# A change to a kernel

A Trainium2 kernel in raw Bass. Each change is traced through the code before it is run; then its result is given, and at the end why.

## The inputs

From the reference program:

~~~python
kernel_name = 'mk_vit_tower_cls_d1_tok_img1024_r4_c891e0'
~~~

The reference program's inputs, by name, type and shape:

~~~text
x: float32 [8, 3, 128, 128]
cls_tok: float32 [1, 1, 256]
L0_tok_W: float32 [768, 256]
L0_attn_Wq: float32 [256, 256]
L0_attn_bq: float32 [256]
L0_attn_Wk: float32 [256, 256]
L0_attn_bk: float32 [256]
L0_attn_Wv: float32 [256, 256]
L0_attn_bv: float32 [256]
L0_attn_Wpos: float32 [256, 256]
L0_attn_Wf: float32 [256, 256]
L0_attn_bf: float32 [256]
L0_attn_u: float32 [16, 16]
L0_attn_v: float32 [16, 16]
L0_attn_gamma: float32 [256]
L0_attn_beta: float32 [256]
L0_ffn_gate_w: float32 [256, 8]
L0_ffn_w1: float32 [8, 256, 512]
L0_ffn_b1: float32 [8, 512]
L0_ffn_w2: float32 [8, 512, 256]
L0_ffn_b2: float32 [8, 256]
L0_ffn_ln_g: float32 [8, 256]
L0_ffn_ln_b: float32 [8, 256]
~~~

## The kernel

This version passes the check below. Parts that the changes do not touch are left out, as marked.

~~~python
from contextlib import ExitStack
import concourse.bass as bass
from concourse import mybir
F32 = mybir.dt.float32
F32R = mybir.dt.float32r
U32 = mybir.dt.uint32
ALU = mybir.AluOpType
ACT = mybir.ActivationFunctionType
AX = mybir.AxisListType.X
P = 128
B = 8
NP = 64
S = NP + 1
D = 256
DC = D // P
H = 16
HD = D // H
QH = 4
NQ = H // QH
T = B * NP // P
FP = 3 * 16 * 16
KP = FP // P
E = 8
F = 2 * D
FC = F // P
HALF = B + T // 2 * P
NT = 2 * HALF
EPS = 1e-5
EPS_FFN = 1e-6
QC = QH * S
def column(n):
    return 0 if n == T else B + (n - 2) * P if n >= 2 else HALF + B + n * P
def constants():
    import numpy as np
    at, parts, n = {}, [], 0
    def put(name, a):
        nonlocal n
        a = np.asarray(a, np.float32)
        full = np.zeros((P, a.shape[1]), np.float32)
        full[:a.shape[0]] = a
        at[name] = (n, n + a.shape[1])
        n += a.shape[1]
        parts.append(full)
# ... lines 44 to 52 left out
    put("head", np.concatenate([p[:, None] // HD + 8 * g == np.arange(H)[None] for g in range(DC)], 1))
    put("parity", p[:, None] // NP == (np.arange(D)[None] // HD) % 2)
    put("image", p[:, None] // H == np.arange(B)[None])
    put("headof", p[:, None] % H == np.arange(H)[None])
    put("headrow", np.arange(H)[:, None] == np.arange(D)[None] // HD)
    put("iota", np.broadcast_to(np.arange(E), (P, E)))
    put("e", np.full((P, T + 1), np.e))
    put("zero", np.zeros((P, DC * B)))
# ... lines 61 to 66 left out
PARAMS = ["bq", "bk", "bv", "u", "v", "gamma", "beta"]
def build(nc, consts, params, xp, cls_tok, tok_w, wq, wk, wv, wpos, wf, bf, gate_w, w1, b1t, w2, b2,
          ln_g, ln_b, out, at):
    with ExitStack() as ctx:
        def sb(name, shape, dt=F32):
            return ctx.enter_context(nc.sbuf_tensor(name, shape, dt))
        def sem(name):
            return ctx.enter_context(nc.semaphore(name))
        C = sb("C", [P, consts.shape[1]])
        def const(name, rows=P):
            return C[0:rows, at[name][0]:at[name][1]]
        ident = const("ident")
        PAR = sb("PAR", [P, len(PARAMS) * DC])
        def par(name, g):
            k = PARAMS.index(name) * DC + g
            return PAR[:, k:k + 1]
# ... lines 83 to 104 left out
        rstd = sb("rstd", [P, T + 1])
        xnT = sb("xnT", [P, 2, DC, 2, 2, NP])
        xnT_cls = sb("xnT_cls", [P, DC, B])
        quT = sb("quT", [P, DC, T * P])
# ... lines 109 to 113 left out
        p_quad = sb("p_quad", [P, DC, QH, S])
        z_cls = sb("z_cls", [P, DC, B, H])
        z_last = sb("z_last", [P, DC, B, H])
        z_next = sb("z_next", [P, DC, B, H])
# ... lines 118 to 121 left out
        e_cls = sb("e_cls", [P, S])
        p_cls = sb("p_cls", [P, 2, NP])
        e_cls0 = sb("e_cls0", [P, B])
        outT = sb("outT", [P, DC, B, NP])
        outT_cls = sb("outT_cls", [P, DC, B])
        small = sb("small", [P, 8])
# ... lines 128 to 171 left out
        acc_cls = sb("acc_cls", [B, D])
        kq_n, pt_n, em_n, sc_n = B * DC * QC, B * (H // 2) * S, (S + 1) * H, H * S
        with nc.sbuf_tensor("arena", [P, kq_n + pt_n + 2 * (em_n + 2 * sc_n + H * NP)], F32) as arena:
            o = 0
            k_quad = arena[:, o:o + kq_n].rearrange("p (b g q s) -> p b g q s", b=B, g=DC, q=QH)
            o += kq_n
            probT = arena[:, o:o + pt_n].rearrange("p (b h s) -> p b h s", b=B, s=S)
            o += pt_n
            emb = arena[:, o:o + 2 * em_n].rearrange("p (n m h) -> p n m h", n=2, h=H)
            o += 2 * em_n
            shifted = arena[:, o:o + 2 * sc_n].rearrange("p (n j h) -> p n j h", n=2, h=H)
            o += 2 * sc_n
            score = arena[:, o:o + 2 * sc_n].rearrange("p (n h j) -> p n h j", n=2, h=H)
            o += 2 * sc_n
            prob = arena[:, o:o + 2 * H * NP].rearrange("p (n h j) -> p n h j", n=2, h=H)
        hid = sb("hid", [P, FC, NT])
        HIGH = T * P + B
        hid_lh = sb("hid_lh", [P, 2, FC, HIGH + NT], F32R)
        g_rows = sb("g_rows", [P, E, D])
        acc = sb("acc", [P, T, D])
        b2_rows = sb("b2_rows", [P, E, D])
        psum = ctx.enter_context(nc.psum_tensor("psum", [P, 8, 512], F32))
        scratch = nc.dram_tensor("shift_scratch", [T * P * (S + 1) * H], F32, kind="Internal")
        s_const, s_par, s_cls = sem("s_const"), sem("s_par"), sem("s_cls")
        s_wtok = [sem(f"s_wtok{i}") for i in range(2)]
        s_xp = [sem(f"s_xp{t}") for t in range(T)]
        s_wqk, s_wv, s_wp, s_wf, s_bf = (sem(f"s_{x}") for x in ("wqk", "wv", "wp", "wf", "bf"))
        s_gw, s_b1, s_b2, s_g, s_lnb, s_clsrows = (sem(f"s_{x}") for x in ("gw", "b1", "b2", "g", "lnb", "clsrows"))
        s_w1raw = [sem(f"s_w1raw{i}") for i in range(2)]
        s_w2raw = [sem(f"s_w2raw{i}") for i in range(2)]
        names = """
            zeros bias2 hps hsb hbf var1 rstd1 xn tz xnT pos_ps p_sb p_quad qps q_ev vps v_ev kps k_ev
            k_quad z_cls cls_qk cls_v q0_ev k0_ev v0_ev z_spread emb_ps emb_a emb_v emb_out shift_in
            ac_ps added maxed subbed exped summed recip normed clsac_ps cls_max cls_exp cls_norm
            tables pad cls_bd cls_sub e0 tcls_ps tcls_ev te_ps te_ev te0_ps te0_ev pv_ps pv_ev wf_ps h2 h2cls wfcls_ps
            var2 rstd2 xt tx_ps tx_h tx_l gw_split gate_ps gate_sb tops diff dexp wE wET_ps wET wcol_ps
            wsel lnb_ps acc0
            w1h w1l w2h w2l hid_ps gelu hsplit o_ps r negm sq escale xb scaled p2
            gateT_ps gateT cls_row o_cls x_cls last_bias last_y last_g last_acc
            cls_var cls_rs y_cls clsout_ps clsout out vchain gchain
        """.split()
        sems = {n: sem("s_" + n) for n in names}
        block = ctx.enter_context(nc.Block())
        @block.sync
        def _(sp):
            sp.dma_start(xp_sb[:, 0, :], xp[0]).then_inc(s_xp[0], 16)
            for k in (0, KP // 2):
                sp.dma_start(w_tok[:, k:k + KP // 2, :],
                             tok_w[k * P:(k + KP // 2) * P, :].rearrange("(k p) n -> p k n", p=P))\
                    .then_inc(s_wtok[k // (KP // 2)], 16)
            for t in range(1, T):
                sp.dma_start(xp_sb[:, t, :], xp[t]).then_inc(s_xp[t], 16)
            sp.dma_start(w_v[:, :, :], wv.rearrange("(k p) n -> p k n", p=P)).then_inc(s_wv, 16)
            sp.dma_start(bf_rows[:, :], bf.rearrange("(o d) -> o d", o=1).broadcast_to([P, D])).then_inc(s_bf, 16)
            for e in range(2):
                sp.dma_start(w1_raw[:, e, :].rearrange("p (k n) -> p k n", k=DC),
                             w1[e].rearrange("(k p) n -> p k n", p=P)).then_inc(s_w1raw[e], 16)
                sp.dma_start(w2_raw[:, e, :].rearrange("p (k n) -> p k n", k=FC),
                             w2[e].rearrange("(k p) n -> p k n", p=P)).then_inc(s_w2raw[e], 16)
            sp.dma_start(w_f[:, :, :], wf.rearrange("(k p) n -> p k n", p=P)).then_inc(s_wf, 16)
            sp.dma_start(w_gate[:, :, :], gate_w.rearrange("(k p) n -> p k n", p=P)).then_inc(s_gw, 16)
            sp.dma_start(b1_cols[:, :, :], b1t).then_inc(s_b1, 16)
            sp.dma_start(lnb_rows[:, :], ln_b).then_inc(s_lnb, 16)
            for dst, src in ((b2_cls, b2), (g_cls, ln_g), (lnb_cls, ln_b)):
                for e in range(E):
                    sp.dma_start(dst[e * B:(e + 1) * B, :], src[e:e + 1, :].broadcast_to([B, D]))\
                        .then_inc(s_clsrows, 16)
            for t in range(T):
                sp.wait_ge(sems["emb_a"], 2 * (t + 1))
                sp.wait_ge(sems["emb_v"], 2 * (t + 1))
                sp.dma_start(bass.AP(scratch, t * P * em_n, [[em_n, P], [1, em_n]]),
                             emb[:, t % 2, :, :].rearrange("p m h -> p (m h)")).then_inc(sems["emb_out"], 16)
                sp.wait_ge(sems["emb_out"], 16 * (t + 1))
                if t >= 2:
                    sp.wait_ge(sems["added"], t - 1)
                for i in range(2):
                    src = bass.AP(scratch, (t * P + i * NP) * em_n + (S - 1) * H, [[S * H, NP], [1, S * H]])
                    sp.dma_start(shifted[i * NP:(i + 1) * NP, t % 2, :, :].rearrange("p j h -> p (j h)"), src)\
                        .then_inc(sems["shift_in"], 16)
            sp.wait_ge(sems["wf_ps"], T + 1)
            sp.dma_start(b2_rows[:, :, :], b2.rearrange("(o e) d -> o e d", o=1).broadcast_to([P, E, D]))\
                .then_inc(s_b2, 16)
            sp.dma_start(g_rows[:, :, :], ln_g.rearrange("(o e) d -> o e d", o=1).broadcast_to([P, E, D]))\
                .then_inc(s_g, 16)
            def load_w1(e, p, n):
                sp.wait_ge(sems["w1h"], e - 1)
                sp.wait_ge(sems["w1l"], e - 1)
                sp.dma_start(w1_raw[:, p, :].rearrange("p (k n) -> p k n", k=DC),
                             w1[bass.ds(e, 1)].rearrange("o (k p) n -> p (o k) n", p=P)).then_inc(s_w1raw[p], 16)
            def load_w2(e, p, n):
                sp.wait_ge(sems["w2h"], e - 1)
                sp.wait_ge(sems["w2l"], e - 1)
                sp.dma_start(w2_raw[:, p, :].rearrange("p (k n) -> p k n", k=FC),
                             w2[bass.ds(e, 1)].rearrange("o (k p) n -> p (o k) n", p=P)).then_inc(s_w2raw[p], 16)
            with sp.Fori(0, (E - 2) // 2) as i:
                for p in range(2):
                    load_w1(2 * i + 2 + p, p, i)
                    load_w2(2 * i + 2 + p, p, i)
            for e in range(E):
                sp.wait_ge(sems["cls_row"], e + 1)
                for part in range(2):
                    sp.dma_start(o_cls[e * B:(e + 1) * B, part, :], cls_rows[part * B:(part + 1) * B, e, :])\
                        .then_inc(sems["o_cls"], 16)
            for t in range(2):
                sp.wait_ge(sems["p2"], T * (E - 2) + 2 + t + 1)
                for i in range(2):
                    sp.dma_start(out[2 * t + i, 1:S, :], acc[i * NP:(i + 1) * NP, t, :]).then_inc(sems["out"], 16)
            sp.wait_ge(sems["clsout"], 1)
            sp.dma_start(out[:, 0, :], acc_cls[:, :]).then_inc(sems["out"], 16)
            sp.wait_ge(sems["out"], 16 * (2 * T + 1))
        def keys(pool, t, quad):
            pool.wait_ge(sems["k_ev"], 2 * (t + 1))
            if t == 0:
                pool.wait_ge(sems["k0_ev"], DC)
            for b in (2 * t, 2 * t + 1):
                for g in range(DC):
                    nc.gpsimd.tensor_tensor(k_quad[:, b, g, :, :],
                                            kT[:, g, b, :].unsqueeze(1).to_broadcast([P, QH, S]),
                                            quad.to_broadcast([P, QH, S]), ALU.mult)\
                        .then_inc(sems["k_quad"], 1)
        def split_w1(eng, e, p, landed):
            eng.wait_ge(s_w1raw[p], landed)
            eng.wait_ge(sems["w1h"], e + 1)
            nc.gpsimd.tensor_tensor(w1_l[:, p, :], w1_raw[:, p, :], w1_h[:, p, :].bitcast(F32), ALU.subtract)\
                .then_inc(sems["w1l"], 1)
        def split_w2(eng, e, p, landed):
            eng.wait_ge(s_w2raw[p], landed)
            eng.wait_ge(sems["w2h"], e + 1)
            nc.gpsimd.tensor_tensor(w2_l[:, p, :], w2_raw[:, p, :], w2_h[:, p, :].bitcast(F32), ALU.subtract)\
                .then_inc(sems["w2l"], 1)
        def w1_high(act, e, p, landed):
            act.wait_ge(s_w1raw[p], landed)
            if not isinstance(e, int) or e >= 2:
                act.wait_ge(sems["hid_ps"], FC * (e - 1))
                act.wait_ge(sems["w1l"], e - 1)
            nc.scalar.activation(w1_h[:, p, :], w1_raw[:, p, :], ACT.Copy).then_inc(sems["w1h"], 1)
        def w2_high(act, e, p, landed):
            act.wait_ge(s_w2raw[p], landed)
            if not isinstance(e, int) or e >= 2:
                act.wait_ge(sems["o_ps"], (T + 1) * (e - 1))
                act.wait_ge(sems["w2l"], e - 1)
            nc.scalar.activation(w2_h[:, p, :], w2_raw[:, p, :], ACT.Copy).then_inc(sems["w2h"], 1)
        def tx_high(act, n):
            rows = P if n < T else B
            c0 = column(n)
            act.wait_ge(sems["tx_ps"], n + 1)
            nc.scalar.activation(xT_h[:, :, c0:c0 + rows],
                                 psum[:, 4 + n % 2, 0:DC * rows].rearrange("p (k n) -> p k n", k=DC), ACT.Copy)\
                .then_inc(sems["tx_h"], 1)
        @block.gpsimd
        def _(pool):
            chain = [0]
            def link(ins):
                chain[0] += 1
                ins.then_inc(sems["gchain"], 1)
                pool.wait_ge(sems["gchain"], chain[0])
            nc.gpsimd.memset(emb[:, :, 0, :], 0.0).then_inc(sems["zeros"], 1)
            nc.gpsimd.memset(gate[:, T, :], 0.0).then_inc(sems["zeros"], 1)
            pool.wait_ge(s_const, 16)
            def rsqrt(col, rows, n, signal, src, dst):
                nc.gpsimd.tensor_tensor(dst, src, C[0:rows, at["power"][0]:at["power"][0] + n], ALU.pow)\
                    .then_inc(sems[signal], 1)
            def normalise(t):
                pool.wait_ge(sems["recip"], t + 1)
                if t >= 2:
                    pool.wait_ge(sems["te_ps"], 2 * (t - 1))
                    pool.wait_ge(sems["te0_ps"], t - 1)
                nc.gpsimd.tensor_tensor(prob[:, t % 2, :, :], score[:, t % 2, :, 1:S],
                                        ri[:, t % 2, :].unsqueeze(2).to_broadcast([P, H, NP]), ALU.mult)\
                    .then_inc(sems["normed"], 1)
                nc.gpsimd.tensor_tensor(prob0[:, t % 2, :], score[:, t % 2, :, 0], ri[:, t % 2, :], ALU.mult)\
                    .then_inc(sems["normed"], 1)
# ... lines 344 to 360 left out
            def rstd2(n):
                pool.wait_ge(sems["var2"], n + 1)
                rsqrt(n, P, 1, "rstd2", var[:, n:n + 1], rstd[:, n:n + 1])
# ... lines 364 to 374 left out
            def plus_b2(e, p):
                if not isinstance(e, int) or e >= 2:
                    pool.wait_ge(sems["r"], T * (e - 1))
                nc.gpsimd.tensor_tensor(xb[:, p, :, :], xn[:, :, :],
                                        b2_rows[:, bass.ds(e, 1), :].to_broadcast([P, T, D]), ALU.add)\
                    .then_inc(sems["xb"], 1)
            def scale_of(e, p, t0=0, n=T, done=0):
                pool.wait_ge(sems["sq"], T * e + t0 + n)
                ts = slice(t0, t0 + n)
                nc.gpsimd.tensor_tensor(e_var[:, p, ts], sq_sum[:, p, ts], const("eps")[:, ts], ALU.add)\
                    .then_inc(sems["escale"], 1)
                pool.wait_ge(sems["escale"], 3 * e + done + 1)
                nc.gpsimd.tensor_tensor(e_rstd[:, p, ts], e_var[:, p, ts],
                                        C[:, at["power"][0]:at["power"][0] + n], ALU.pow)\
                    .then_inc(sems["escale"], 1)
                pool.wait_ge(sems["escale"], 3 * e + done + 2)
                nc.gpsimd.tensor_tensor(e_scale[:, p, ts], e_rstd[:, p, ts], wE_of(e)[:, ts], ALU.mult)\
                    .then_inc(sems["escale"], 1)
            def wE_of(e):
                return wE_d[:, 0:T, bass.ds(e, 1)].rearrange("p t o -> p (t o)")
            pool.wait_ge(s_b2, 16)
            pool.wait_ge(sems["xt"], T + 1)
# ... lines 397 to 400 left out
            def slot(e, p, k):
                if not isinstance(e, int) or e + 1 < E:
                    split_w2(pool, e + 1, 1 - p, 16 * (k + 1 + p))
                if not isinstance(e, int) or e + 2 < E:
                    split_w1(pool, e + 2, p, 16 * (k + 2))
                if not isinstance(e, int) or e + 1 < E:
                    plus_b2(e + 1, 1 - p)
                scale_of(e, p)
# ... lines 409 to 414 left out
            def bias_of(e, i, t0):
                p = e % 2
                pool.wait_ge(sems["negm"], T * (e + 1))
                pool.wait_ge(sems["escale"], 3 * (e + 1) + 3 * i)
                nc.gpsimd.tensor_tensor(last_bias[:, i, t0:T], neg_mean[:, p, t0:T], e_scale[:, p, t0:T], ALU.mult)\
                    .then_inc(sems["last_bias"], 1)
            def add_tile(e, t, y, n):
                pool.wait_ge(sems["last_y"], n + 1)
                nc.gpsimd.tensor_tensor(y, y, g_rows[:, e, :], ALU.mult).then_inc(sems["last_g"], 1)
                pool.wait_ge(sems["last_g"], n + 1)
                if e == E - 2:
                    pool.wait_ge(sems["p2"], T * (E - 3) + t + 1)
                else:
                    pool.wait_ge(sems["last_acc"], 2)
                nc.gpsimd.tensor_tensor(acc[:, t, :], acc[:, t, :], y, ALU.add).then_inc(sems["last_acc"], 1)
            bias_of(E - 2, 0, 2)
            for t in range(2, T):
# ... lines 432 to 442 left out
        def _(act):
            act.dma_start(PAR[:, :], params).then_inc(s_par, 16)
            act.dma_start(h_cls[:, :], cls_tok.rearrange("a b d -> (a b) d").broadcast_to([B, D])).then_inc(s_cls, 16)
            act.dma_start(C[:, :], consts).then_inc(s_const, 16)
            act.dma_start(w_p[:, :, :], wpos.rearrange("(k p) n -> p k n", p=P)).then_inc(s_wp, 16)
# ... lines 448 to 450 left out
            def norm_turned(n):
                act.wait_ge(sems["tz"], n + 2)
                if n >= 2:
                    act.wait_ge(sems["vps"], n - 1)
                for k in range(DC):
                    nc.scalar.activation(xnT[:, n % 2, k, :, :, :],
                                         psum[:, 4 + n % 2, k * P:(k + 1) * P]
                                         .rearrange("p (i s) -> p i s", i=2).unsqueeze(2)
                                         .to_broadcast([P, 2, 2, NP]), ACT.Identity, scale=par("gamma", k), bias=par("beta", k))\
                        .then_inc(sems["xnT"], 1)
            def exponential(t):
                act.wait_ge(sems["subbed"], t + 1)
                nc.scalar.activation(score[:, t % 2, :, :], score[:, t % 2, :, :], ACT.Exp,
                                     scale=1.0 / float(D) ** 0.5).then_inc(sems["exped"], 1)
# ... lines 465 to 475 left out
            for n in range(T):
                act.wait_ge(sems["qps"], n + 1)
                for g in range(DC):
                    q_ps = psum[:, 6, g * P:(g + 1) * P]
                    for dst, bias in ((quT, bqu), (qvT, bqv)):
                        nc.scalar.activation(dst[:, g, n * P:(n + 1) * P], q_ps, ACT.Identity,
                                             bias=bias[:, g:g + 1]).then_inc(sems["q_ev"], 1)
                if n + 1 < T:
# ... lines 484 to 488 left out
                if n >= 2:
                    act.wait_ge(sems["emb_out"], 16 * (n - 1))
                for q in range(2):
                    act.wait_ge(sems["emb_ps"], NQ * n + q + 1)
                    nc.scalar.activation(emb[:, n % 2, 1:S + 1, q * QH:(q + 1) * QH].rearrange("p m h -> p h m"),
                                         psum[:, q, 0:QC].rearrange("p (h m) -> p h m", h=QH), ACT.Copy)\
                        .then_inc(sems["emb_a"], 1)
            def turned(t):
                for half in range(2):
                    act.wait_ge(sems["te_ps"], 2 * t + half + 1)
                    for i in range(2):
                        nc.scalar.activation(probT[:, 2 * t + i, 4 * half:4 * half + 4, 1:S],
                                             psum[:, 4 + half, :].rearrange("p (h i s) -> p h i s", h=4, i=2)[:, :, i, :],
                                             ACT.Copy).then_inc(sems["te_ev"], 1)
            def key0_turned(t):
                act.wait_ge(sems["te0_ps"], t + 1)
                nc.scalar.activation(probT_cls[:, 2 * t:2 * t + 2, 1:S],
                                     psum[0:H, 7, 3 * P:4 * P].rearrange("p (i s) -> p i s", i=2), ACT.Copy)\
                    .then_inc(sems["te0_ev"], 1)
# ... lines 508 to 545 left out
            def hidden(e, p, m):
                act.wait_ge(sems["hid_ps"], FC * e + m + 1)
                if not isinstance(e, int) or e >= 1:
                    act.wait_ge(sems["hsplit"], 2 * (FC * (e - 1) + m + 1))
                if not isinstance(e, int) or e >= 2:
                    act.wait_ge(sems["o_ps"], (T + 1) * (e - 1))
                for dst in (hid[:, m, :], hid_lh[:, p, m, HIGH:HIGH + NT]):
                    nc.scalar.activation(dst.rearrange("p (a n) -> p a n", a=2),
                                         psum[:, 2 * (m % 2):2 * (m % 2) + 2, 0:HALF], ACT.Gelu,
                                         bias=b1_cols[:, bass.ds(e, 1), m]).then_inc(sems["gelu"], 1)
            def square(e, p, t):
                act.wait_ge(sems["negm"], T * e + t + 1)
                if not isinstance(e, int) or T * e + t > 1:
                    act.wait_ge(sems["sq"], T * e + t - 1)
                nc.scalar.activation(sq_junk[t % 2], res[:, p, t, :], ACT.Square, bias=neg_mean[:, p, t:t + 1],
                                     accum_out=sq_sum[:, p, t:t + 1]).then_inc(sems["sq"], 1)
            for m in range(FC):
                hidden(0, 0, m)
            def cls_row(e):
                act.wait_ge(sems["o_ps"], (T + 1) * e + (1 if isinstance(e, int) and e == E - 1 else T + 1))
                nc.scalar.activation(cls_rows[:, bass.ds(e, 1), :].rearrange("p o d -> p (o d)"),
                                     psum[0:2 * B, 7 if isinstance(e, int) and e == E - 1 else 6, 0:D], ACT.Copy)\
                    .then_inc(sems["cls_row"], 1)
            def slot(e, p, k):
                for m in range(FC):
                    hidden(e + 1, 1 - p, m)
                    if m == 0 and (not isinstance(e, int) or e >= 1):
                        cls_row(e - 1)
                    if m >= 1:
                        square(e, p, m - 1)
                    if m == 0:
                        w2_high(act, e + 1, 1 - p, 16 * (k + 1 + p))
                    if m == 1 and (not isinstance(e, int) or e + 2 < E):
                        w1_high(act, e + 2, p, 16 * (k + 2))
                square(e, p, FC - 1)
            slot(0, 0, 0)
            with act.Fori(0, 2) as i:
                slot(2 * i + 1, 1, i)
                slot(2 * i + 2, 0, i + 1)
            for e in range(5, E - 1):
                slot(e, e % 2, e // 2)
            def last_tile(e, i, t, y):
                p = e % 2
                act.wait_ge(sems["last_bias"], i + 1)
                nc.scalar.activation(y, res[:, p, t, :], ACT.Identity, scale=e_scale[:, p, t:t + 1],
                                     bias=last_bias[:, i, t:t + 1]).then_inc(sems["last_y"], 1)
            cls_row(E - 2)
            cls_row(E - 1)
            for t in range(2, T):
                last_tile(E - 2, 0, t, last_y[0][:, t, :])
            for t in range(T):
                square(E - 1, (E - 1) % 2, t)
            last_tile(E - 1, 1, T - 1, last_y[1][:, 0, :])
            for t in (T - 1, T - 2):
                if t == T - 1:
                    act.wait_ge(sems["last_acc"], 3)
                else:
                    act.wait_ge(sems["p2"], T * (E - 2) + 2 + t + 1)
                for i in range(2):
                    act.dma_start(out[2 * t + i, 1:S, :], acc[i * NP:(i + 1) * NP, t, :]).then_inc(sems["out"], 16)
        @block.vector
        def _(dve):
            chain = [0]
            def link(ins):
                chain[0] += 1
                ins.then_inc(sems["vchain"], 1)
                dve.wait_ge(sems["vchain"], chain[0])
            def norm1(x, rows, n):
                link(nc.vector.bn_stats(stats[0:rows, n, :], x))
                link(nc.vector.bn_aggr(mv[0:rows, n, :], stats[0:rows, n, :]))
                nc.vector.tensor_scalar(var[0:rows, n:n + 1], mv[0:rows, n, 1:2], 1.0 + EPS, EPS * EPS,
                                        ALU.mult, ALU.add).then_inc(sems["var1"], 1)
            def scale1(x, dst, rows, n, count):
                dve.wait_ge(sems["rstd1"], count)
                nc.vector.tensor_scalar(dst, x, mv[0:rows, n, 0:1], rstd[0:rows, n:n + 1], ALU.subtract, ALU.mult)\
                    .then_inc(sems["xn"], 1)
            dve.wait_ge(s_cls, 16)
            norm1(h_cls[:, :], B, T)
            dve.wait_ge(s_par, 16)
            nc.vector.tensor_tensor(bqu[:, :], PAR[:, 0:DC], PAR[:, 3 * DC:4 * DC], ALU.add).then_inc(sems["bias2"], 1)
            nc.vector.tensor_tensor(bqv[:, :], PAR[:, 0:DC], PAR[:, 4 * DC:5 * DC], ALU.add).then_inc(sems["bias2"], 1)
            scale1(h_cls[:, :], xn_cls[:, :], B, T, 1)
            def scores(t):
                p = t % 2
                dve.wait_ge(sems["ac_ps"], t + 1)
                dve.wait_ge(sems["shift_in"], 32 * (t + 1))
                if t >= 2:
                    dve.wait_ge(sems["normed"], 2 * (t - 1))
                nc.vector.tensor_tensor(score[:, p, :, :].rearrange("p (q h) j -> p q h j", q=NQ),
                                        psum[:, 0:NQ, 0:QC].rearrange("p q (h j) -> p q h j", h=QH),
                                        shifted[:, p, :, :].rearrange("p j (q h) -> p q h j", q=NQ), ALU.add)\
                    .then_inc(sems["added"], 1)
            def less_maximum(t):
                p = t % 2
                dve.wait_ge(sems["added"], t + 1)
                nc.vector.tensor_reduce(mx[:, p, :], score[:, p, :, :], AX, ALU.max).then_inc(sems["maxed"], 1)
                dve.wait_ge(sems["maxed"], t + 1)
                nc.vector.tensor_tensor(score[:, p, :, :], score[:, p, :, :],
                                        mx[:, p, :].unsqueeze(2).to_broadcast([P, H, S]), ALU.subtract)\
                    .then_inc(sems["subbed"], 1)
            def sums(t):
                p = t % 2
                dve.wait_ge(sems["exped"], t + 1)
                nc.vector.tensor_reduce(rs[:, p, :], score[:, p, :, :], AX, ALU.add).then_inc(sems["summed"], 1)
                dve.wait_ge(sems["summed"], t + 1)
                nc.vector.reciprocal(ri[:, p, :], rs[:, p, :]).then_inc(sems["recip"], 1)
            def tile_norm(t):
                dve.wait_ge(sems["hsb"], t + 1)
                norm1(h_tok[:, t, :], P, t)
            def tile_scale(t):
                scale1(h_tok[:, t, :], xn[:, t, :], P, t, t + 2)
            def spread_next():
                dve.wait_ge(sems["q_ev"], 4 * T)
                for g in range(DC):
                    first = qvT[:, g, :].rearrange("p (b n) -> p b n", b=B)[:, :, 0:1]
                    nc.vector.tensor_tensor(z_next[:, g, :, :],
                                            const("head")[:, g * H:(g + 1) * H].unsqueeze(1).to_broadcast([P, B, H]),
                                            first.to_broadcast([P, B, H]), ALU.mult).then_inc(sems["z_spread"], 1)
            tile_norm(0)
            tile_norm(1)
# ... lines 666 to 676 left out
            dve.wait_ge(sems["bias2"], 2)
            dve.wait_ge(sems["cls_qk"], 1)
            cq = psum[:, 6, 0:4 * B].rearrange("p (c g b) -> p c g b", c=2, g=DC)
            for g in range(DC):
                nc.vector.tensor_scalar(q0u[:, g, :], cq[:, 0, g, :], bqu[:, g:g + 1], None, ALU.add)\
                    .then_inc(sems["q0_ev"], 1)
                nc.vector.tensor_scalar(q0v[:, g, :], cq[:, 0, g, :], bqv[:, g:g + 1], None, ALU.add)\
                    .then_inc(sems["q0_ev"], 1)
                nc.vector.tensor_scalar(kT[:, g, :, 0], cq[:, 1, g, :], par("bk", g), None, ALU.add)\
                    .then_inc(sems["k0_ev"], 1)
            dve.wait_ge(sems["cls_v"], 1)
            nc.vector.tensor_tensor(v0_row[:, :], psum[0:H, 7, 0:D], const("headrow", H), ALU.mult)\
                .then_inc(sems["v0_ev"], 1)
            tile_norm(3)
            tile_scale(2)
            dve.wait_ge(sems["zeros"], 2)
            dve.wait_ge(sems["q0_ev"], 2 * DC)
            for g in range(DC):
                head = const("head")[:, g * H:(g + 1) * H]
                nc.vector.tensor_tensor(z_cls[:, g, :, :], head.unsqueeze(1).to_broadcast([P, B, H]),
                                        q0u[:, g, :].unsqueeze(2).to_broadcast([P, B, H]), ALU.mult)\
                    .then_inc(sems["z_spread"], 1)
                nc.vector.tensor_tensor(z_last[:, g, :, :], head.unsqueeze(1).to_broadcast([P, B, H]),
                                        q0v[:, g, :].unsqueeze(2).to_broadcast([P, B, H]), ALU.mult)\
                    .then_inc(sems["z_spread"], 1)
            tile_scale(3)
            for n in range(T):
# ... lines 704 to 713 left out
                if n >= 2:
                    dve.wait_ge(sems["emb_out"], 16 * (n - 1))
                for q in (2, 3):
                    dve.wait_ge(sems["emb_ps"], NQ * n + q + 1)
                    nc.vector.tensor_copy(emb[:, n % 2, 1:S + 1, q * QH:(q + 1) * QH].rearrange("p m h -> p h m"),
                                          psum[:, q, 0:QC].rearrange("p (h m) -> p h m", h=QH))\
                        .then_inc(sems["emb_v"], 1)
                if n == T - 1:
                    spread_next()
# ... lines 723 to 740 left out
            def norm2_scale(n):
                rows = P if n < T else B
                h = h_tok[:, n, :] if n < T else h_cls[:, :]
                x = xn[:, n, :] if n < T else xn_cls[:, :]
                dve.wait_ge(sems["rstd2"], n + 1)
                nc.vector.tensor_scalar(x, h, mv[0:rows, n, 0:1], rstd[0:rows, n:n + 1], ALU.subtract, ALU.mult)\
                    .then_inc(sems["xt"], 1)
            def tx_low(n):
                rows = P if n < T else B
                c0 = column(n)
                dve.wait_ge(sems["tx_h"], n + 1)
                nc.vector.tensor_tensor(xT_l[:, :, c0:c0 + rows],
                                        psum[:, 4 + n % 2, 0:DC * rows].rearrange("p (k n) -> p k n", k=DC),
                                        xT_h[:, :, c0:c0 + rows].bitcast(F32), ALU.subtract).then_inc(sems["tx_l"], 1)
# ... lines 755 to 769 left out
            link(nc.vector.reciprocal(small[:, 2:3], small[:, 1:2]))
            nc.vector.tensor_scalar(p_cls[:, :, :], e_cls[:, 1:S].unsqueeze(1).to_broadcast([P, 2, NP]),
                                    small[:, 2:3], None, ALU.mult).then_inc(sems["cls_norm"], 1)
            nc.vector.tensor_scalar(e_cls0[:, :], const("image"), e_cls[:, 0:1], small[:, 2:3], ALU.mult, ALU.mult)\
# ... lines 774 to 776 left out
            for par_ in range(2):
                rows = slice(par_ * NP, (par_ + 1) * NP)
                nc.vector.tensor_copy(probT[rows, :, :, 0],
                                      psum[rows, 7, 0:P].rearrange("p (b h a) -> p b h a", b=B, a=2)[:, :, :, par_])\
# ... lines 781 to 806 left out
            def hsplit(e, p, m):
                dve.wait_ge(sems["gelu"], 2 * (FC * e + m + 1))
                if not isinstance(e, int) or e >= 2:
                    dve.wait_ge(sems["o_ps"], (T + 1) * (e - 1))
                nc.vector.tensor_tensor(hid_lh[:, p, m, T * P:HIGH], hid[:, m, 0:B],
                                        hid_lh[:, p, m, HIGH:HIGH + B].bitcast(F32), ALU.subtract)\
                    .then_inc(sems["hsplit"], 1)
                nc.vector.tensor_tensor(hid_lh[:, p, m, 0:T * P].rearrange("p (a n) -> p a n", a=2),
                                        hid[:, m, :].rearrange("p (a n) -> p a n", a=2)[:, :, B:],
                                        hid_lh[:, p, m, HIGH:].bitcast(F32)
                                        .rearrange("p (a n) -> p a n", a=2)[:, :, B:], ALU.subtract)\
                    .then_inc(sems["hsplit"], 1)
# ... lines 819 to 845 left out
            def residual(e, p, t):
                last = isinstance(e, int) and e == E - 1
                dve.wait_ge(sems["o_ps"], (T + 1) * e + t + (2 if last else 1))
                if t == 0:
                    dve.wait_ge(sems["xb"], e + 1)
                nc.vector.scalar_tensor_tensor(res[:, p, t, :], psum[:, 4 + t % 2, 0:D], 1.0, xb[:, p, t, :],
                                               ALU.mult, ALU.add, accum_out=res_sum[:, p, t:t + 1])\
                    .then_inc(sems["r"], 1)
                dve.wait_ge(sems["r"], T * e + t + 1)
                nc.vector.tensor_scalar(neg_mean[:, p, t:t + 1], res_sum[:, p, t:t + 1], -1.0 / D, None, ALU.mult)\
                    .then_inc(sems["negm"], 1)
            def add_expert(e, p, t, n=None):
                if n is None:
                    n = T * e + t
                if t == 0:
                    dve.wait_ge(sems["escale"], 3 * e + 3)
                if not isinstance(n, int) or n >= 1:
                    dve.wait_ge(sems["p2"], n)
                nc.vector.scalar_tensor_tensor(scaled[:, :], res[:, p, t, :], neg_mean[:, p, t:t + 1],
                                               g_rows[:, bass.ds(e, 1), :].rearrange("p o d -> p (o d)"),
                                               ALU.add, ALU.mult).then_inc(sems["scaled"], 1)
                dve.wait_ge(sems["scaled"], n + 1)
                nc.vector.scalar_tensor_tensor(acc[:, t, :], scaled[:, :], e_scale[:, p, t:t + 1], acc[:, t, :],
                                               ALU.mult, ALU.add).then_inc(sems["p2"], 1)
            for m in range(1, FC):
                if m == FC - 1:
                    dve.wait_ge(sems["wET_ps"], 1)
                    nc.vector.tensor_copy(wET[:, :, :], psum[0:E, 7, 0:T * P].rearrange("p (t n) -> p t n", t=T))\
                        .then_inc(sems["wET"], 1)
                hsplit(0, 0, m)
            def start_acc(t):
                dve.wait_ge(sems["lnb_ps"], t + 1)
                nc.vector.tensor_tensor(acc[:, t, :], psum[:, 6 + t % 2, 0:D], h_tok[:, t, :], ALU.add)\
                    .then_inc(sems["acc0"], 1)
            def class_rows():
                dve.wait_ge(sems["wcol_ps"], 1)
                nc.vector.tensor_tensor_reduce(wcol_x[:, :], psum[0:E * B, 7, D:D + E], const("expert", E * B), 1.0, 0.0,
                                               ALU.mult, ALU.add, wcol[:, :]).then_inc(sems["wsel"], 1)
                dve.wait_ge(sems["wsel"], 1)
                nc.vector.tensor_scalar(wsel[:, :], const("imageof", E * B), wcol[:, :], None, ALU.mult)\
                    .then_inc(sems["wsel"], 1)
                dve.wait_ge(s_clsrows, 16 * 3 * E)
                nc.vector.tensor_tensor(x_cls[:, :], psum[0:E * B, 7, 0:D], b2_cls[:, :], ALU.add)\
                    .then_inc(sems["x_cls"], 1)
            def slot(e, p, k):
                for m in range(FC):
                    hsplit(e + 1, 1 - p, m)
                    if isinstance(e, int) and e == 0 and m < 2:
                        start_acc(2 * m)
                        start_acc(2 * m + 1)
                    residual(e, p, m)
                    if not isinstance(e, int) or e >= 1:
                        add_expert(e - 1, 1 - p, m)
                    if isinstance(e, int) and e == 0 and m == 2:
                        class_rows()
            slot(0, 0, 0)
            dve.wait_ge(s_g, 16)
            with dve.Fori(0, 2) as i:
                slot(2 * i + 1, 1, i)
                slot(2 * i + 2, 0, i + 1)
            for e in range(5, E - 1):
                slot(e, e % 2, e // 2)
            e, p = E - 1, (E - 1) % 2
            for t in range(T):
                if t < 2:
                    add_expert(e - 1, 1 - p, t)
                residual(e, p, t)
            add_expert(e, p, 0, T * (E - 2) + 2)
            dve.wait_ge(sems["o_cls"], 16 * 2 * E)
            dve.wait_ge(sems["x_cls"], 1)
            link(nc.vector.tensor_tensor(r_cls[:, :], o_cls[:, 0, :], o_cls[:, 1, :], ALU.add))
            link(nc.vector.tensor_tensor(r_cls[:, :], r_cls[:, :], x_cls[:, :], ALU.add))
            link(nc.vector.bn_stats(stats[0:E * B, T, :], r_cls[:, :]))
            link(nc.vector.bn_aggr(mv[0:E * B, T, :], stats[0:E * B, T, :]))
            nc.vector.tensor_scalar(cls_small[:, 3:4], mv[0:E * B, T, 1:2], EPS_FFN, None, ALU.add)\
                .then_inc(sems["cls_var"], 1)
            link(nc.vector.scalar_tensor_tensor(r_cls[:, :], r_cls[:, :], mv[0:E * B, T, 0:1], g_cls[:, :],
                                                ALU.subtract, ALU.mult))
            add_expert(e, p, 1, T * (E - 2) + 3)
            dve.wait_ge(sems["cls_rs"], 1)
            nc.vector.scalar_tensor_tensor(r_cls[:, :], r_cls[:, :], cls_small[:, 4:5], lnb_cls[:, :],
                                           ALU.mult, ALU.add).then_inc(sems["y_cls"], 1)
            dve.wait_ge(sems["last_acc"], 1)
            dve.wait_ge(sems["escale"], 3 * e + 6)
            add_expert(e, p, 2, T * (E - 2) + 4)
            dve.wait_ge(sems["clsout_ps"], 1)
            nc.vector.tensor_tensor(acc_cls[:, :], psum[0:B, 7, 0:D], h_cls[:, :], ALU.add).then_inc(sems["clsout"], 1)
        @block.tensor
        def _(pe):
            mm = nc.tensor.matmul
            def embed(t):
                pe.wait_ge(s_xp[t], 16)
                if t == T - 1:
                    pe.wait_ge(sems["p_quad"], DC)
                for k in range(KP):
                    if t == 0 and k % (KP // 2) == 0:
                        pe.wait_ge(s_wtok[k // (KP // 2)], 16)
                    last = mm(psum[:, t, 0:D], xp_sb[:, t, k * P:(k + 1) * P], w_tok[:, k, :],
                              start=(k == 0), stop=(k == KP - 1))
                last.then_inc(sems["hps"], 1)
            def turn_xn(t):
                p = t % 2
                pe.wait_ge(sems["xn"], t + 2)
                if t == 1:
                    pe.wait_ge(sems["xnT"], DC)
                if t >= 2:
                    pe.wait_ge(sems["k_ev"], 2 * (t - 1))
                for k in range(DC):
                    last = nc.tensor.transpose(psum[:, 4 + p, k * P:(k + 1) * P], xn[:, t, k * P:(k + 1) * P], ident)
                last.then_inc(sems["tz"], 1)
            def content(t):
                pe.wait_ge(sems["k_quad"], 4 * (t + 1))
                if t + 1 < T:
                    pe.wait_ge(sems["emb_a"], 2 * (t + 2))
                    pe.wait_ge(sems["emb_v"], 2 * (t + 2))
                else:
                    pe.wait_ge(sems["added"], t)
                for q in range(NQ):
                    rows = slice((q % 2) * NP, (q % 2 + 1) * NP)
                    for i in range(2):
                        last = mm(psum[i * NP:(i + 1) * NP, q, 0:QC],
                                  quT[rows, q // 2, t * P + i * NP:t * P + (i + 1) * NP],
                                  k_quad[rows, 2 * t + i, q // 2, :, :].rearrange("p h s -> p (h s)"),
                                  start=True, stop=True)
                last.then_inc(sems["ac_ps"], 1)
            def qkv(t):
                p = t % 2
                pe.wait_ge(sems["xnT"], DC * (t + 2))
                if t == 0:
                    pe.wait_ge(sems["q0_ev"], 2 * DC)
                    pe.wait_ge(sems["k0_ev"], DC)
                else:
                    pe.wait_ge(sems["q_ev"], 4 * t)
# ... lines 979 to 992 left out
                if t == 0:
                    pe.wait_ge(sems["v0_ev"], 1)
                else:
                    pe.wait_ge(sems["v_ev"], t)
# ... lines 997 to 1001 left out
            def positions(t):
# ... lines 1003 to 1005 left out
                for q in range(NQ):
                    if t == 0:
                        pe.wait_ge(sems["hsb"], T)
                    elif q < 2:
                        pe.wait_ge(sems["emb_a"], 2 * (t - 1) + q + 1)
                    else:
                        pe.wait_ge(sems["emb_v"], 2 * (t - 1) + q - 1)
                    rows = slice((q % 2) * NP, (q % 2 + 1) * NP)
                    mm(psum[:, q, 0:QC], qvT[rows, q // 2, t * P:(t + 1) * P],
                       p_quad[rows, q // 2, :, :].rearrange("p h s -> p (h s)"), start=True, stop=True)\
                        .then_inc(sems["emb_ps"], 1)
            embed(0)
            embed(1)
# ... lines 1019 to 1035 left out
            for c, w in enumerate((w_q, w_k)):
                for g in range(DC):
                    for k in range(DC):
                        last = mm(psum[:, 6, (c * DC + g) * B:(c * DC + g + 1) * B], w[:, k, g * P:(g + 1) * P],
                                  xnT_cls[:, k, :], start=(k == 0), stop=(k == DC - 1))
            last.then_inc(sems["cls_qk"], 1)
            pe.wait_ge(s_wv, 16)
            for k in range(DC):
                last = mm(psum[0:H, 7, 0:D], xnT_cls[:, k, 0:1].to_broadcast([P, H]), w_v[:, k, :],
                          start=(k == 0), stop=(k == DC - 1))
            last.then_inc(sems["cls_v"], 1)
            embed(3)
            def class_content():
                pe.wait_ge(sems["z_spread"], 2 * DC)
                pe.wait_ge(sems["k_ev"], 2 * T)
                pe.wait_ge(sems["q_ev"], 4 * T)
                pe.wait_ge(sems["v_ev"], T)
                for half in range(2):
                    for g in range(DC):
                        mm(psum[:, 6 + half, 0:4 * S], z_cls[:, g, :, :].rearrange("p b h -> p (b h)"),
                           kT[:, g, 4 * half:4 * half + 4, :].rearrange("p b s -> p (b s)"),
                           start=(g == 0), stop=(g == DC - 1))
            def class_positions():
                pe.wait_ge(sems["z_spread"], 3 * DC)
                for g in range(DC):
                    mm(psum[:, 7, 4 * S:4 * S + 1], z_last[:, g, :, :].rearrange("p b h -> p (b h)"), pT[:, g, S - 1:S],
                       start=(g == 0), stop=(g == DC - 1))
                for g in range(DC):
                    last = mm(psum[:, 7, 4 * S + 2:5 * S], z_next[:, g, :, :].rearrange("p b h -> p (b h)"),
                              pT[:, g, 0:S - 2], start=(g == 0), stop=(g == DC - 1))
                last.then_inc(sems["clsac_ps"], 1)
            def turn_classes():
                pe.wait_ge(sems["cls_norm"], 1)
                nc.tensor.transpose(psum[:, 7, 0:P], p_cls[:, :, :].rearrange("p a s -> p (a s)"), ident)
                pe.wait_ge(sems["e0"], 1)
                mm(psum[0:H, 7, P:P + B], const("headof"), e_cls0[:, :], start=True, stop=True)\
                    .then_inc(sems["tcls_ps"], 1)
# ... lines 1073 to 1085 left out
            def turn_0(t):
                p = t % 2
                if t == 0:
                    pe.wait_ge(sems["tcls_ev"], 3)
                else:
                    pe.wait_ge(sems["pv_ev"], 4 * t)
                nc.tensor.transpose(psum[0:H, 7, 3 * P:4 * P], prob0[:, p, :], ident).then_inc(sems["te0_ps"], 1)
# ... lines 1093 to 1119 left out
            def turn_x(n):
                rows = P if n < T else B
                if n >= 2:
                    pe.wait_ge(sems["tx_l"], n - 1)
                x = xn[:, n, :] if n < T else xn_cls[:, :]
                pe.wait_ge(sems["xt"], n + 1)
                pe.wait_ge(sems["te_ev"], 4 * T)
                for k in range(DC):
                    last = nc.tensor.transpose(psum[:, 4 + n % 2, k * rows:(k + 1) * rows], x[:, k * P:(k + 1) * P],
                                               ident[0:rows, 0:rows])
                last.then_inc(sems["tx_ps"], 1)
# ... lines 1131 to 1246 left out
            def norm_bias(t):
                if t == 0:
                    pe.wait_ge(sems["wET"], 1)
                    pe.wait_ge(s_lnb, 16)
                if t >= 2:
                    pe.wait_ge(sems["acc0"], t - 1)
                mm(psum[:, 6 + t % 2, 0:D], wET[:, t, :], lnb_rows[:, :], start=True, stop=True)\
                    .then_inc(sems["lnb_ps"], 1)
            def cls_rows_of():
                pe.wait_ge(sems["acc0"], T)
                mm(psum[0:E * B, 7, D:D + E], const("spread", B), wE[0:B, T, :], start=True, stop=True)
                mm(psum[0:E * B, 7, 0:D], const("spread", B), xn_cls[:, :], start=True, stop=True)\
                    .then_inc(sems["wcol_ps"], 1)
            def slot(e, p, k):
                for m in range(FC):
                    hidden(e + 1, 1 - p, m)
                    if isinstance(e, int) and e == 0 and m < 2:
                        norm_bias(2 * m)
                        norm_bias(2 * m + 1)
                    output(e, p, m)
                    if isinstance(e, int) and e == 0 and m == 2:
                        cls_rows_of()
                output_cls(e, p)
# ... lines 1270 to 1281 left out
def kernel(x, cls_tok, L0_tok_W, L0_attn_Wq, L0_attn_bq, L0_attn_Wk, L0_attn_bk, L0_attn_Wv, L0_attn_bv,
# ... lines 1283 to 1301 left out
    args = [nc.dram_tensor(k, a.shape, mybir.dt.from_np(a.dtype), kind="ExternalInput").ap()
            for k, a in arrays.items()]
    out = nc.dram_tensor("out", (B, S, D), F32, kind="ExternalOutput").ap()
# ... lines 1305 to 1308 left out
~~~

## The check

Each version is built for the chip and then run in the instruction-level simulator with its race detector on. The run must end, and the outputs must be finite and agree with the reference within bounds. A version can fail by a data race, a semaphore race, a deadlock, NaN or inf, wrong values, a read of memory that it has not written, or a refusal by the build. The simulator fills memory that was never written with NaN and refuses most reads of bytes that still belong to an earlier tile. The race detector takes semaphore waits and drains, with what follows from them, as order. Queue order serves between TensorE's matmuls and transposes, except in the row-tile case below; on another engine it does not order a compute instruction's write after an earlier compute instruction's read, whatever the distance. It also counts as data races, when nothing orders them, two engines on one PSUM bank and 32-partition quadrant, reads included; two matmuls from different row tiles of one tiling mode into one bank and quadrant; and two Pool instructions in which different Q7 cores both read or both write the same 16 partitions, the cores being counted from each operand's start partition. A wait on an engine's compute instruction covers its earlier compute instructions. Most reads of SBUF or PSUM bytes last written under another tensor's name are refused, padding included.

## Change 1, to the kernel above

~~~diff
--- before.py
+++ after.py
@@ -233,9 +233,8 @@
             sp.dma_start(b1_cols[:, :, :], b1t).then_inc(s_b1, 16)
             sp.dma_start(lnb_rows[:, :], ln_b).then_inc(s_lnb, 16)
             for dst, src in ((b2_cls, b2), (g_cls, ln_g), (lnb_cls, ln_b)):
-                for e in range(E):
-                    sp.dma_start(dst[e * B:(e + 1) * B, :], src[e:e + 1, :].broadcast_to([B, D]))\
-                        .then_inc(s_clsrows, 16)
+                sp.dma_start(dst[:, :], src.rearrange("e (o d) -> e o d", o=1).broadcast_to([E, B, D]))\
+                    .then_inc(s_clsrows, 16)
             for t in range(T):
                 sp.wait_ge(sems["emb_a"], 2 * (t + 1))
                 sp.wait_ge(sems["emb_v"], 2 * (t + 1))
@@ -244,10 +243,8 @@
                 sp.wait_ge(sems["emb_out"], 16 * (t + 1))
                 if t >= 2:
                     sp.wait_ge(sems["added"], t - 1)
-                for i in range(2):
-                    src = bass.AP(scratch, (t * P + i * NP) * em_n + (S - 1) * H, [[S * H, NP], [1, S * H]])
-                    sp.dma_start(shifted[i * NP:(i + 1) * NP, t % 2, :, :].rearrange("p j h -> p (j h)"), src)\
-                        .then_inc(sems["shift_in"], 16)
+                src = bass.AP(scratch, t * P * em_n + (S - 1) * H, [[NP * em_n, 2], [S * H, NP], [1, S * H]])
+                sp.dma_start(shifted[:, t % 2, :, :].rearrange("p j h -> p (j h)"), src).then_inc(sems["shift_in"], 16)
             sp.wait_ge(sems["wf_ps"], T + 1)
             sp.dma_start(b2_rows[:, :, :], b2.rearrange("(o e) d -> o e d", o=1).broadcast_to([P, E, D]))\
                 .then_inc(s_b2, 16)
@@ -274,11 +271,10 @@
                         .then_inc(sems["o_cls"], 16)
             for t in range(2):
                 sp.wait_ge(sems["p2"], T * (E - 2) + 2 + t + 1)
-                for i in range(2):
-                    sp.dma_start(out[2 * t + i, 1:S, :], acc[i * NP:(i + 1) * NP, t, :]).then_inc(sems["out"], 16)
+                sp.dma_start(out[2 * t:2 * t + 2, 1:S, :], acc[:, t, :]).then_inc(sems["out"], 16)
             sp.wait_ge(sems["clsout"], 1)
             sp.dma_start(out[:, 0, :], acc_cls[:, :]).then_inc(sems["out"], 16)
-            sp.wait_ge(sems["out"], 16 * (2 * T + 1))
+            sp.wait_ge(sems["out"], 16 * (T + 1))
         def keys(pool, t, quad):
             pool.wait_ge(sems["k_ev"], 2 * (t + 1))
             if t == 0:
@@ -601,8 +597,7 @@
                     act.wait_ge(sems["last_acc"], 3)
                 else:
                     act.wait_ge(sems["p2"], T * (E - 2) + 2 + t + 1)
-                for i in range(2):
-                    act.dma_start(out[2 * t + i, 1:S, :], acc[i * NP:(i + 1) * NP, t, :]).then_inc(sems["out"], 16)
+                act.dma_start(out[2 * t:2 * t + 2, 1:S, :], acc[:, t, :]).then_inc(sems["out"], 16)
         @block.vector
         def _(dve):
             chain = [0]
@@ -628,7 +623,7 @@
             def scores(t):
                 p = t % 2
                 dve.wait_ge(sems["ac_ps"], t + 1)
-                dve.wait_ge(sems["shift_in"], 32 * (t + 1))
+                dve.wait_ge(sems["shift_in"], 16 * (t + 1))
                 if t >= 2:
                     dve.wait_ge(sems["normed"], 2 * (t - 1))
                 nc.vector.tensor_tensor(score[:, p, :, :].rearrange("p (q h) j -> p q h j", q=NQ),
@@ -884,7 +879,7 @@
                 dve.wait_ge(sems["wsel"], 1)
                 nc.vector.tensor_scalar(wsel[:, :], const("imageof", E * B), wcol[:, :], None, ALU.mult)\
                     .then_inc(sems["wsel"], 1)
-                dve.wait_ge(s_clsrows, 16 * 3 * E)
+                dve.wait_ge(s_clsrows, 16 * 3)
                 nc.vector.tensor_tensor(x_cls[:, :], psum[0:E * B, 7, 0:D], b2_cls[:, :], ALU.add)\
                     .then_inc(sems["x_cls"], 1)
             def slot(e, p, k):
@@ -910,7 +905,8 @@
                 if t < 2:
                     add_expert(e - 1, 1 - p, t)
                 residual(e, p, t)
-            add_expert(e, p, 0, T * (E - 2) + 2)
+            for t in range(2):
+                add_expert(e, p, t, T * (E - 2) + 2 + t)
             dve.wait_ge(sems["o_cls"], 16 * 2 * E)
             dve.wait_ge(sems["x_cls"], 1)
             link(nc.vector.tensor_tensor(r_cls[:, :], o_cls[:, 0, :], o_cls[:, 1, :], ALU.add))
@@ -921,13 +917,12 @@
                 .then_inc(sems["cls_var"], 1)
             link(nc.vector.scalar_tensor_tensor(r_cls[:, :], r_cls[:, :], mv[0:E * B, T, 0:1], g_cls[:, :],
                                                 ALU.subtract, ALU.mult))
-            add_expert(e, p, 1, T * (E - 2) + 3)
+            dve.wait_ge(sems["last_acc"], 1)
+            dve.wait_ge(sems["escale"], 3 * e + 6)
+            add_expert(e, p, 2, T * (E - 2) + 4)
             dve.wait_ge(sems["cls_rs"], 1)
             nc.vector.scalar_tensor_tensor(r_cls[:, :], r_cls[:, :], cls_small[:, 4:5], lnb_cls[:, :],
                                            ALU.mult, ALU.add).then_inc(sems["y_cls"], 1)
-            dve.wait_ge(sems["last_acc"], 1)
-            dve.wait_ge(sems["escale"], 3 * e + 6)
-            add_expert(e, p, 2, T * (E - 2) + 4)
             dve.wait_ge(sems["clsout_ps"], 1)
             nc.vector.tensor_tensor(acc_cls[:, :], psum[0:B, 7, 0:D], h_cls[:, :], ALU.add).then_inc(sems["clsout"], 1)
         @block.tensor
~~~

### Trace

1. The diff in order:
- The sync class rows: three DMAs replace 24 into `b2_cls`, `g_cls` and `lnb_cls`, on `s_clsrows`.
- The sync shift load: one DMA per tile replaces two, from `scratch` into `shifted`, on `shift_in`.
- The sync output: one DMA per tile for t = 0 and 1, and the final wait on `out` becomes `16 * (T + 1)`.
- The Activation output: one DMA per tile for t = 3 and 2.
- `scores`: the wait becomes `16 * (t + 1)`.
- `class_rows`: the wait becomes `16 * 3`.
- The Vector tail: `add_expert(e, p, 1, ...)` moves before the class rows, and `add_expert(e, p, 2, ...)` with its two waits moves before the wait on `cls_rs`.

2. Class rows. The source is `src.rearrange("e (o d) -> e o d", o=1).broadcast_to([E, B, D])`, which is [8, 8, 256] with step 0 in the middle. The destination is `dst[:, :]`. Its extent follows from `x_cls[:, :]` being computed as `psum[0:E * B, 7, 0:D]` plus `b2_cls[:, :]`, and from `g_cls[:, :]` and `lnb_cls[:, :]` being combined with `r_cls[:, :]`, all on 64 rows. Row 8e+b therefore receives `src[e]`. At e=0 this fills rows 0 to 7, at e=4 rows 32 to 39, at e=7 rows 56 to 63, the same rows as the removed `dst[e * B:(e + 1) * B, :]`. No row stays unwritten. A repeated source element is allowed by the Trainium skill on DMA (a broadcast source may repeat), and the destination names each element once.

3. The count on `s_clsrows`: three DMAs of 16 give 48, and the wait is `16 * 3` = 48. That is the complete total, so no partial mixture of increments can satisfy it. `g_cls` and `lnb_cls` are read later on the same Vector stream, after that wait.

4. Shift load addressing. The source is `[[NP * em_n, 2], [S * H, NP], [1, S * H]]` at offset `t * P * em_n + (S - 1) * H`. With em_n = 66*16 = 1056, S*H = 1040 and (S-1)*H = 1024:
- i=0, row 0 starts at t*135168 + 1024, as before.
- i=1, row 0 starts at t*135168 + 67584 + 1024, which equals the old `(t * P + i * NP) * em_n + (S - 1) * H`.
- The last row of a half ends at 1024 + 63*1040 + 1040 = 67584, exactly the end of that half.

So nothing crosses into another image or beyond the scratch tensor. The destination is 128 partitions of 1040 contiguous elements, with partition i*64 + row. Its partition axis is dim 0 alone; the three-dimensional side is DRAM.

5. Could the unequal shapes, [2, 64, 1040] against [128, 1040], be illegal for a DMA? Both hold 133120 elements in the same order. The Trainium skill on DMA describes an engine count k dividing the slowest dimensions of both sides, so the two sides may be divided differently; here 2 and 128 give k = 2. Descriptors per engine are far below 65,535. The output pair [2, 64, 256] against [128, 256] and the class rows [8, 8, 256] against [64, 256] are of the same kind. Any shape assertion in the builder is not printed, so it remains an unseen risk rather than a finding.

6. The waits on `shift_in`. Tile t now adds 16, and `scores(t)` waits for 16, 32, 48, 64. Can another tile's increments meet the wait for tile 0? The tile 1 load can be issued before `scores(0)`, because only t >= 2 waits on `added`. On silicon the skill warns that partial increments of two DMAs in flight can mix on one semaphore. The former version had that same overlap, with two DMAs per tile on the same queue and the wait at 32, and it meets the check's semaphore rule. The edit halves both increments and thresholds and does not add a new issuer or overlap. The loads for t=2 follow `added` >= 1 and for t=3 `added` >= 2, so `shifted` slot reuse keeps its order.

7. Scratch order: `emb_out` >= 16(t+1) is still waited on before the load, so the row data has landed. The removed loop carried no wait of its own.

8. Outputs. For t=0, `out[0:2, 1:S, :]` takes `acc[:, 0, :]`: image 0 from partitions 0 to 63, image 1 from 64 to 127. For t=3, images 6 and 7. The p2 waits are 27, 28 and, on Activation, 29 for t=2; `last_acc` >= 3 guards t=3. DMAs on `out`: two on sync, two on Activation, one class DMA, total 5*16 = 80, matching `16 * (T + 1)`. Row 0 of each image is separate from rows 1 to 64.

9. The Vector tail, e=7, p=1. `add_expert(7, 1, 0, 26)` waits `escale` >= 24 and p2 >= 26, then raises p2 to 27. `add_expert(7, 1, 1, 27)` waits p2 >= 27, writes `scaled`, waits `scaled` >= 28 and raises p2 to 28. Does tile 1 lose an ordering it had? Between its old and new places stand `o_cls`, `x_cls` and own-chain waits, none of which carries Pool's scale result. Its guard for `e_scale` was already `escale` >= 24, so nothing is lost. `scaled` is overwritten only after p2 confirms its previous reader.

10. Tile 2: `last_acc` >= 1, then `escale` >= 27, then n=28 with p2 >= 28. All three waits moved along with it, and `acc[:, 2, :]` was added to by Pool's `add_tile(6, 2)` before the first of those counts. P2 is 29 afterwards, the value Activation expects.

11. Could the earlier waits for `last_acc` and `escale` close a cycle with Pool's `cls_rs`? The Pool tail is partly left out. Yet `cls_var` is raised before these waits, so a Pool instruction that needs it can proceed. `add_tile(6, t)` needs p2 >= 23 and 24, reached long before, and Activation's `last_y`, which follows its class rows and Pool's bias. The second expert-7 scale needs squares of tiles 2 and 3, and those need `negm` up to 32, all raised by the residual loop ahead. No printed producer waits on `y_cls`, `clsout` or p2 = 29 on this path.

12. The class chain: the `link` after the in-place product orders `r_cls` before the later in-place step, which waits `cls_rs`. Tile 2's instructions touch `scaled`, `acc`, `res` and `g_rows`, not `r_cls` or `cls_small`. The PE's `clsout_ps` is only delayed, and the final read of bank 7 still follows it.

13. Weighing: counts, addresses and moved waits all agree. The riskiest new access is the combined shift load, closed by the 67584 bound and the wait at `16 * (t + 1)`; the residual doubt is the builder's view of unequal DMA shapes and the left-out Pool tail. A pass is expected.

Verdict before the run: it passes the check (chance of passing: 87 in 100).

### Result

The version failed with a semaphore race.

~~~text
SemaphoreRace: SP (I-80) increments semaphore 155:s_shift_in from 16 to 32 and is not ordered after DVE (I-1016)'s wait for it >= 16, which can be met by SP (I-75) (incremented it to 16) and also by this update: on hardware the wait may pass after either.
~~~

## Trying a fix

The SP lines I-75 and I-80 are the combined `shifted` loads of tiles 0 and 1. DVE I-1016 is the wait for 16 in `scores(0)`. Tile 1's load waits only for `emb_a`, `emb_v` and `emb_out`; `added` is waited for from t = 2. So its increment, 16 to 32, is not ordered after `scores(0)`'s wait. It must then follow tile 0's increment, and merging the halves set that off: likely because the slowest dimensions 64 and 64 allowed 16 engines, while 2 and 128 allow 2. Step 6 checked overlap but dismissed it. The repair has to keep the other tile's load off the waited count. Two semaphores by `t % 2` do so without delaying tile 1; `added` orders each slot's next load. `s_clsrows` and `out` wait for complete totals.

~~~diff
--- before.py
+++ after.py
@@ -202,5 +202,5 @@
         names = """
             zeros bias2 hps hsb hbf var1 rstd1 xn tz xnT pos_ps p_sb p_quad qps q_ev vps v_ev kps k_ev
-            k_quad z_cls cls_qk cls_v q0_ev k0_ev v0_ev z_spread emb_ps emb_a emb_v emb_out shift_in
+            k_quad z_cls cls_qk cls_v q0_ev k0_ev v0_ev z_spread emb_ps emb_a emb_v emb_out shift_in0 shift_in1
             ac_ps added maxed subbed exped summed recip normed clsac_ps cls_max cls_exp cls_norm
             tables pad cls_bd cls_sub e0 tcls_ps tcls_ev te_ps te_ev te0_ps te0_ev pv_ps pv_ev wf_ps h2 h2cls wfcls_ps
@@ -245,5 +245,6 @@
                     sp.wait_ge(sems["added"], t - 1)
                 src = bass.AP(scratch, t * P * em_n + (S - 1) * H, [[NP * em_n, 2], [S * H, NP], [1, S * H]])
-                sp.dma_start(shifted[:, t % 2, :, :].rearrange("p j h -> p (j h)"), src).then_inc(sems["shift_in"], 16)
+                sp.dma_start(shifted[:, t % 2, :, :].rearrange("p j h -> p (j h)"), src)\
+                    .then_inc(sems[f"shift_in{t % 2}"], 16)
             sp.wait_ge(sems["wf_ps"], T + 1)
             sp.dma_start(b2_rows[:, :, :], b2.rearrange("(o e) d -> o e d", o=1).broadcast_to([P, E, D]))\
@@ -624,5 +625,5 @@
                 p = t % 2
                 dve.wait_ge(sems["ac_ps"], t + 1)
-                dve.wait_ge(sems["shift_in"], 16 * (t + 1))
+                dve.wait_ge(sems[f"shift_in{p}"], 16 * (t // 2 + 1))
                 if t >= 2:
                     dve.wait_ge(sems["normed"], 2 * (t - 1))
~~~

Tiles 0 and 2 count 16 and 32 on one semaphore, tiles 1 and 3 on the other. Tile 2's load follows `added` >= 1 and tile 3's follows `added` >= 2, so each later increment follows the wait before it. One more semaphore should still fit by a count of the printed names. A second fault in the moved Vector tail or another merged DMA could still show, as could a left-out use of the old name; both look unlikely. Chance of passing: 87 in 100.

The patched version passed the check.

The run confirms that splitting `shift_in` by `t % 2` clears the semaphore race. All the merged DMAs and the moved Vector tail passed in the same run, the patched version not having been run on a chip. The patch cures the fault and gives up no overlap: tile 1's load still waits for no `added`. Its price is one semaphore. The reading of 16 engines against 2 stays a likelihood; no run isolates it.

## Why change 1 failed

For a wait for at least a count, an increment that it did not count is safe if it is ordered after the wait, or after the increments that the wait counted. Tile 1's load was placed after neither. The later tiles share the fault: t = 2 follows only `added` >= 1, so it is not held behind the wait of `scores(1)`, and t = 3 is likewise not held behind that of `scores(2)`.

Before the change no printed wait put tile 1's loads after the wait of `scores(0)` either. What protected them can only be the second kind of order; the runs do not show it.

On a chip, the Trainium skill on DMA says that two DMAs in flight on one semaphore can pass a wait early, and with k = 2 the sequencer writes 14 of each 16 at once. Here the full `emb_out` count stands between the two loads, so early harm is not shown.

The trace in hindsight. Step 6 went wrong. It saw that "only t >= 2 waits on `added`" and that partial increments can mix, then let the former version's pass stand as proof: "it meets the check's semaphore rule". It never asked whether tile 1's increment was ordered after the wait or after the increment that the wait counts.

"The edit halves both increments and thresholds" compares counts, but the change also altered the shape of each transfer. Step 5 found k = 2 and did not carry it to the semaphore, where 14 of each 16 no longer stand for landed data.

Step 13's claim that the counts agree is true as arithmetic but settles no order, and its claim that the wait at `16 * (t + 1)` closes the shift load is false: tile 1's load can also meet tile 0's wait. Recounted numbers that hold are 48 on `s_clsrows`, 80 on `out`, the 67584 bound and the p2 values.

To carry over. When the DMAs of a loop that share one semaphore are merged or reshaped, check for each wait whether the next iteration's DMA can be issued before it, and whether its increment is still ordered after those that the wait counts; a HWDGE transfer on few engines weakens the count, since 16 − k arrives at once.
